# A change to a kernel

A Trainium2 kernel in raw Bass. Each change is traced through the code before it is run; then its result is given, and at the end why.

## The inputs

From the reference program:

~~~python
kernel_name = 'mk_decoder_preln_d1_seqx_r2_241b6b'
~~~

The reference program's inputs, by name, type and shape:

~~~text
x: float32 [8, 224, 512]
ctx_1024: float32 [8, 750, 512]
L0_attn_mask: int32 [2, 1024]
L0_attn_q_w: float32 [512, 512]
L0_attn_q_b: float32 [512]
L0_attn_k_w: float32 [512, 512]
L0_attn_k_b: float32 [512]
L0_attn_v_w: float32 [512, 512]
L0_attn_v_b: float32 [512]
L0_attn_out_w: float32 [512, 512]
L0_attn_out_b: float32 [512]
L0_xattn_Wq: float32 [512, 512]
L0_xattn_bq: float32 [512]
L0_xattn_Wkv: float32 [512, 1024]
L0_xattn_bkv: float32 [1024]
L0_xattn_Wo: float32 [512, 512]
L0_xattn_bo: float32 [512]
L0_ffn_Wr: float32 [8, 512]
L0_ffn_br: float32 [8]
L0_ffn_Wl1: float32 [8, 512, 2048]
L0_ffn_bl1: float32 [8, 2048]
L0_ffn_Wl2: float32 [8, 1024, 512]
L0_ffn_bl2: float32 [8, 512]
L0_ffn_biases_N: float32 [8]
~~~

## The kernel

This version passes the check below. Parts that the changes do not touch are left out, as marked.

~~~python
from contextlib import ExitStack
import numpy as np
import concourse.bass as bass
from concourse import mybir
F32 = mybir.dt.float32
F32R = mybir.dt.float32r
I32 = mybir.dt.int32
U32 = mybir.dt.uint32
ALU = mybir.AluOpType
ACT = mybir.ActivationFunctionType
AX = mybir.AxisListType
P = 128
BANK = 512
B, S, D = 8, 224, 512
# ... lines 15 to 18 left out
QR = S // 2
# ... lines 20 to 24 left out
STEPS = B * GROUPS
DMA = 16
# ... lines 27 to 31 left out
    return [(0, whole), (whole, rows)] if whole < rows else [(0, rows)]
def as_f32(ap):
# ... lines 34 to 50 stand in the diff
    def bank(self, name):
        return self.stack.enter_context(self.nc.psum_tensor(name, [P, BANK], F32))
    def sem(self, name):
        self.sems.append(self.nc.alloc_semaphore(name=name))
        return self.sems[-1]
EXPERTS, HID = 8, 1024
TILES = TOK // QR
STEP_ROWS = P
MOST_STEPS = -(-TOK // STEP_ROWS)
FIRST_TILES = 12
FIRST_STEPS = 3
FIRST_ROWS = FIRST_STEPS * STEP_ROWS
SPOTS = EXPERTS * MOST_STEPS + 1
LOOPS = (2 * TOK + FIRST_ROWS + EXPERTS * (STEP_ROWS - 1)) // STEP_ROWS // 2
MOE_STEPS = 2 * LOOPS + 4
PAIRS_AT = 2 * MOE_STEPS + 1
SPOT_AT = PAIRS_AT + 1
HCH = 4
HC = HID // HCH
def opening_phase(nc, sems, *, x, ctx, weights, biases, q, k, v, middle, w_raw, xh, k_lin_out, k_hot_out, q_rows_out, first_qk, first_ctx, ident):
    TT = 4
    N = TT * QR
# ... lines 73 to 82 left out
        table[key] = len(table)
# ... lines 84 to 135 left out
        x_loaded = [c.sem(f"p_x_loaded{i}") for i in range(2)]
# ... lines 137 to 145 left out
        t_ready = c.sem("p_t_ready")
# ... lines 147 to 159 left out
        turn = c.sem("p_turn")
# ... lines 161 to 530 left out
def middle_phase(nc, sems, *, x, ctx, middle, biases, q1, k1, v1, k2, v2, q2, x1, k_lin, k_hot, q_rows, first, second, part_max, ident):
# ... lines 532 to 562 left out
        table[key] = len(table)
    for s in range(STEPS):
        for hh in range(4):
# ... lines 566 to 591 left out
        note(prod_at, "q", B - 1, m)
# ... lines 593 to 599 stand in the diff
        cT_lo.append(c.sb("m_cT_lo", [P, KT, CN], F32R))
# ... lines 601 to 604 left out
        out_bias = c.sb("m_out_bias", [P, D])
# ... lines 606 to 617 left out
        xh = c.sb("m_xh", [QR, 2, D])
# ... lines 619 to 639 left out
        x_loaded = c.sem("m_x_loaded")
        xb_ready = c.sem("m_xb_ready")
# ... lines 642 to 646 left out
        t_ready = c.sem("m_t_ready")
# ... lines 648 to 657 left out
        sum_done = c.sem("m_sum_done")
        pv_done = c.sem("m_pv_done")
# ... lines 660 to 673 left out
        turn = c.sem("m_turn")
# ... lines 675 to 782 left out
                def add_out_bias(b):
                    pool.wait_ge(x_loaded, (b + 1) * DMA)
                    pool.tensor_tensor(xh[:, :, :], xh[:, :, :], out_bias[0:QR, :].unsqueeze(1).broadcast_to([QR, 2, D]),
                                       ALU.add).then_inc(xb_ready, 1)
# ... lines 787 to 1085 left out
                def normalise(s):
                    dve.wait_ge(pv_done, s + 1)
                    if s:
                        dve.wait_ge(osplit_ready, s)
                    dve.reciprocal(o_f[:, :], or_bank[:, S:2 * S]).then_inc(rinv_ready, 1)
                    dve.wait_ge(rinv_ready, s + 1)
                    dve.tensor_tensor(o_f[:, :], or_bank[:, 0:S], o_f[:, :], ALU.mult).then_inc(of_ready, 1)
# ... lines 1093 to 1176 left out
def cross_phase(nc, sems, *, q, k, v, x1, k_lin, k_hot, q_rows, first, second, third, w_out, b_out, w_route, b_route, choice_bias, x2, h_out, own_rows, first_h, routing, places, experts, signals, part_max, w1, w2, ident):
# ... lines 1178 to 1187 left out
    z, pick, mask, before = routing
    rows, x_row, table, table_sb = places["rows"], places["x_row"], places["table"], places["table_sb"]
    w1_raw, w2_raw, w1_hi, w1_lo = (experts[n] for n in ("w1_raw", "w2_raw", "w1_hi", "w1_lo"))
    w2_hi, xT_hi, xT_lo = experts["w2_hi"], experts["xT_hi"], experts["xT_lo"]
    GOES = {20: (0, 8), 28: (8, FIRST_TILES)}
    RANKED = {20: 3, 28: 2}
    MOST = 8
    STORING = 25
# ... lines 1196 to 1199 left out
        table[key] = len(table)
    for hh in range(4):
# ... lines 1202 to 1204 left out
        for hh in range(4):
# ... lines 1206 to 1228 left out
    with Core(nc, sems) as c:
# ... lines 1230 to 1237 left out
        prob = [c.sb("a_prob0", [CR, 4, NK, S])]
# ... lines 1239 to 1248 left out
        out_bias = c.sb("a_out_bias", [P, D])
        xh = [c.sb("a_xh", [QR, 2, D]), rows[0:QR, 2:4, :]]
# ... lines 1251 to 1264 left out
        one = c.sb("a_one", [QR, 1])
# ... lines 1266 to 1276 left out
        place = [c.sb(f"a_place{go}", [QR, 2, t1 - t0], U32) for go, (t0, t1) in enumerate(GOES.values())]
        entry = [c.sb(f"a_entry{go}", [QR, 2, t1 - t0, 2]) for go, (t0, t1) in enumerate(GOES.values())]
# ... lines 1279 to 1304 left out
        w_loaded = c.sem("a_w_loaded")
        small_loaded = c.sem("a_small_loaded")
# ... lines 1307 to 1312 stand in the diff
        s_free = c.sem("a_s_free")
        st_ready = c.sem("a_st_ready")
        st_free = c.sem("a_st_free")
        max_ready = c.sem("a_max_ready")
        sum_done = c.sem("a_sum_done")
        pv_done = c.sem("a_pv_done")
        rinv_ready = c.sem("a_rinv_ready")
        of_ready = c.sem("a_of_ready")
# ... lines 1321 to 1330 left out
        turn = c.sem("a_turn")
        chosen = c.sem("a_chosen")
        exp_in, exp_out = c.sem("a_exp_in"), c.sem("a_exp_out")
        entries_ready, entries_stored = c.sem("a_entries_ready"), c.sem("a_entries_stored")
        table_loaded, rows_ready = c.sem("a_table_loaded"), c.sem("a_rows_ready")
        zeros_ready, zeros_stored = c.sem("a_zeros_ready"), c.sem("a_zeros_stored")
        w1_loaded, w2_loaded, row_loaded = signals["w1_loaded"], signals["w2_loaded"], signals["x_loaded"]
        w1hi_ready, w1_ready, x_row_ready = signals["w1hi_ready"], signals["w1_ready"], signals["x_row_ready"]
        w2hi_ready, t_ready, xhi_ready, t_free = signals["w2hi_ready"], signals["t_ready"], signals["xhi_ready"], signals["t_free"]
        def batch_at(s, phase):
            return (s - 4 - phase) // 4 if s >= 4 + phase and s % 4 == phase else None
        def sums_before(s):
            return 4 * s + 4 * min(s, STORING)
        with nc.Block() as block:
            @block.sync
            def _(sp):
# ... lines 1347 to 1401 left out
                sp.dma_start(out_bias[:, :], b_out.partition_broadcast(P)).then_inc(bias_loaded, DMA)
                for s in range(STEPS):
# ... lines 1404 to 1408 left out
                    if s == SLOTS:
                        sp.wait_ge(zeros_ready, 1)
                        sp.sem_inc(turn, 1)
                        for own in own_rows:
                            sp.dma_start(own, places["zeros"][:, :]).then_inc(zeros_stored, DMA)
                        sp.dma_start(table.rearrange("(p n) c -> p (n c)", p=P), places["zeros"][:, 0:2 * SPOTS]).then_inc(zeros_stored, DMA)
                    if STEPS - SLOTS <= s < STEPS - 1:
                        load_expert(s)
                    if batch_at(s, 1) is not None:
# ... lines 1418 to 1423 stand in the diff
                sp.wait_ge(h_stored, B * DMA)
                sp.wait_ge(zeros_stored, 3 * DMA)
            @block.gpsimd
            def _(pool):
# ... lines 1428 to 1432 left out
                def load_x(b):
                    if b >= 2:
                        pool.wait_ge(st_ready, st_at["h", b - 2, 1] + 1)
                        pool.wait_ge(h_stored, (b - 1) * DMA)
                        pool.sem_inc(turn, 1)
                    elif b:
                        pool.wait_ge(w_ready, KT)
                        pool.sem_inc(turn, 1)
                    pool.dma_start(xh[b % 2][:, :, :], x1[S * b:S * b + S, :].rearrange(rows2, p=QR)).then_inc(x_loaded, DMA)
                def add_out_bias(b):
                    pool.wait_ge(x_loaded, (b + 1) * DMA)
                    pool.tensor_tensor(xh[b % 2][:, :, :], xh[b % 2][:, :, :], out_bias[0:QR, :].unsqueeze(1).broadcast_to([QR, 2, D]),
                                       ALU.add).then_inc(xb_ready, 1)
                def sums(s):
                    w = s % 2
                    if s >= 2:
                        pool.wait_ge(pv_done, s - 1)
                    for hh in range(4):
                        pool.wait_ge(st_free, st_at["s", s, hh, 1] + 1)
                        pool.tensor_tensor(part_sum[w][:, hh, :, :], prob[w][:, hh, 0:2, :], prob[w][:, hh, 2:4, :], ALU.add).then_inc(sum_done, 1)
                        if s < STORING:
                            pool.wait_ge(st_free, st_at["s", s, hh, 2] + 1)
                            pool.wait_ge(sum_done, sums_before(s) + 2 * hh + 1)
                            pool.tensor_tensor(part_sum[w][:, hh, :, :], part_sum[w][:, hh, :, :], prob[w][:, hh, 4:6, :], ALU.add).then_inc(sum_done, 1)
# ... lines 1457 to 1464 left out
                def place_constants():
# ... lines 1466 to 1472 left out
                    then(pool.memset(places["earlier"][:, :], 1.0))
                    then(pool.memset(places["lower"][:, :, :], 1.0))
                    later_only(places["earlier"][:, :], [[1, QR]], -1)
                    later_only(places["lower"][:, :, :], [[1, EXPERTS + 1], [-1, EXPERTS]], 0)
                    numbers(places["token"][:, :], [[QR, TILES]], STEP_ROWS, 1)
                    numbers(places["own_row"][:, :], [[0, 1]], 0, 1)
# ... lines 1479 to 1494 stand in the diff
                                            bass.IndirectOffsetOnAxis(ap=x_row[:, st:st + 1], axis=0)).then_inc(row_loaded[st], DMA)
                exact = dict(allow_small_or_imprecise_dtypes=True)
# ... lines 1497 to 1510 left out
                place_constants()
                sums(0)
# ... lines 1513 to 1523 stand in the diff
                        load_x(0)
                    if s == 3:
                        pool.wait_ge(bias_loaded, DMA)
                        add_out_bias(0)
                    if s == 4:
                        load_x(1)
                    if batch_at(s, 2) is not None and batch_at(s, 2) + 2 < B:
                        load_x(batch_at(s, 2) + 2)
# ... lines 1532 to 1543 stand in the diff
            def _(pe):
# ... lines 1545 to 1797 left out
            def _(dve):
# ... lines 1799 to 1822 left out
                def normalise(s):
                    bank = or_bank[s % 2]
                    dve.wait_ge(pv_done, s + 1)
                    if s:
                        dve.wait_ge(of_ready, s)
                    dve.reciprocal(rinv[:, :], bank[:, S:2 * S]).then_inc(rinv_ready, 1)
                    dve.wait_ge(rinv_ready, s + 1)
                    if s:
                        dve.wait_ge(osplit_ready, s)
# ... lines 1832 to 1838 stand in the diff
                    dve.wait_ge(s_ready, at + 1)
                    dve.tensor_tensor(x_new[:, t, :], s_bank[at % SB][0:QR, :], xh[b % 2][:, t, :], ALU.add).then_inc(s_free, 1)
# ... lines 1841 to 1847 left out
                def hidden(b, tiles=(0, 1)):
# ... lines 1849 to 1852 left out
                    for t in tiles:
                        dve.tensor_scalar(xh[b % 2][:, t, :], x_new[:, t, :], mv[:, t, 0:1], rstd[:, t:t + 1], ALU.subtract, ALU.mult).then_inc(h_ready, 1)
                def scores_done(b):
                    at = s_at["route", b]
                    dve.wait_ge(s_ready, at + 1)
                    dve.tensor_tensor(z[:, 2 * b:2 * b + 2, :], s_bank[at % SB][0:QR, 0:2 * EXPERTS].rearrange("p (t e) -> p t e", t=2),
                                      r_bias[:, :].unsqueeze(1).broadcast_to([QR, 2, EXPERTS]), ALU.add).then_inc(s_free, 1)
                def choose(b0, b1, part):
                    t0, n = 2 * b0, 2 * (b1 - b0)
# ... lines 1862 to 1884 left out
                def slots(s, part):
# ... lines 1886 to 1934 left out
                def split_w1(q):
                    dve.wait_ge(w1hi_ready, q + 1)
                    dve.tensor_tensor(w1_lo[q][:, :, :, :], w1_raw[:, q, :, :, :], as_f32(w1_hi[q][:, :, :, :]), ALU.subtract).then_inc(w1_ready, 1)
# ... lines 1938 to 1943 left out
                for s in range(-1, STEPS):
                    for hh in range(4):
# ... lines 1946 to 1984 left out
                        if hh % 2 == 0 and batch_at(s, 1) is not None:
                            residual(batch_at(s, 1), hh // 2)
                            if hh == 2:
# ... lines 1988 to 1994 stand in the diff
                        if s in (20, 28) and hh < 2:
                            choose((s - 12) // 4, (s - 12) // 4 + 2, hh + 3)
                        if (s, hh) == (20, 3):
                            slots(20, 0)
                        if s == 28 and hh >= 2:
# ... lines 2000 to 2024 stand in the diff
                    choose(B - 1, B, part)
                dve.wait_ge(xhi_ready, 1)
                dve.tensor_tensor(xT_lo[:, 0, :, :], or_bank[1][:, :].rearrange("p (k n) -> p k n", k=KT), as_f32(xT_hi[:, 0, :, :]), ALU.subtract).then_inc(t_free, 1)
def moe_phase(nc, sems, *, routing, places, experts, signals, h, w1, w2, b1, b2, ident, out):
    N = TILES - FIRST_TILES
    TE = [QR, N, EXPERTS]
    HT = HC // P
    z, pick, mask, before = routing
    rows, x_row, table, table_sb = places["rows"], places["x_row"], places["table"], places["table_sb"]
    own_row, zeros = places["own_row"], places["zeros"]
# ... lines 2035 to 2041 stand in the diff
        y_row = c.sb("e_y_row", [P, 2], U32)
        y_weight = c.sb("e_y_weight", [P, 2])
        b1_row = c.sb("e_b1_row", [P, 2, 2, HID])
        b2_row = c.sb("e_b2_row", [P, 2, D])
        zmax = c.sb("d_zmax", [QR, N])
# ... lines 2047 to 2065 left out
        place = c.sb("d_place", [QR, 2, N], U32)
        entry = c.sb("d_entry", [QR, 2, N, 2])
        past = c.sb("d_past", [1, MOE_STEPS, EXPERTS])
        past_steps = c.sb("d_past_steps", [1, MOE_STEPS, EXPERTS])
        expert_f = c.sb("d_expert_f", [1, MOE_STEPS])
        expert_of = c.sb("d_expert_of", [1, MOE_STEPS])
# ... lines 2072 to 2077 stand in the diff
        g_hi = c.sb("e_g_hi", [P, 2, HT, P], F32R)
        g_lo = c.sb("e_g_lo", [P, 2, HT, P], F32R)
# ... lines 2080 to 2082 left out
        y_bank = [c.bank(f"e_y_bank{i}") for i in range(2)]
# ... lines 2084 to 2087 left out
        entries_ready, entries_stored = c.sem("d_entries_ready"), c.sem("d_entries_stored")
        table_loaded = c.sem("d_table_loaded")
        w1_loaded, w2_loaded, x_loaded = signals["w1_loaded"], signals["w2_loaded"], signals["x_loaded"]
        w1hi_ready, w1_ready, x_row_ready = signals["w1hi_ready"], signals["w1_ready"], signals["x_row_ready"]
        w2hi_ready, t_ready, xhi_ready, t_free = signals["w2hi_ready"], signals["t_ready"], signals["xhi_ready"], signals["t_free"]
        c.sems += w1_loaded + w2_loaded + x_loaded + [w1hi_ready, w1_ready, x_row_ready, w2hi_ready, t_ready, xhi_ready, t_free]
        b1_loaded = [c.sem(f"e_b1_loaded{i}") for i in range(2)]
        b2_loaded = [c.sem(f"e_b2_loaded{i}") for i in range(2)]
# ... lines 2096 to 2104 left out
        y_ready = c.sem("e_y_ready")
        y_stored = [c.sem(f"e_y_stored{i}") for i in range(2)]
# ... lines 2107 to 2113 stand in the diff
        def use(i, k, n):
            return i + (k + n) // 2 + 1
        def pairs_of(engine):
            return engine.value_load(step_table[0:1, PAIRS_AT:PAIRS_AT + 1], min_val=1, max_val=LOOPS)
        def is_other(engine, st):
            return engine.value_load(step_table[0:1, bass.ds(st + MOE_STEPS, 1)], min_val=0, max_val=1)
        def load_b1(engine, expert, slot):
            engine.dma_start(b1_row[:, slot, :, :], b1[bass.ds(expert, 1), :].rearrange("o (h n) -> (o h) n", h=2).partition_broadcast(P)).then_inc(b1_loaded[slot], DMA)
        def load_b2(engine, expert, slot):
            engine.dma_start(b2_row[:, slot, :], b2[bass.ds(expert, 1), :].rearrange("o d -> (o d)").partition_broadcast(P)).then_inc(b2_loaded[slot], DMA)
        def run(engine, step):
            pairs = pairs_of(engine)
# ... lines 2126 to 2129 left out
        with nc.Block() as block:
            @block.sync
            def _(sp):
# ... lines 2133 to 2139 left out
                def w1_slot(st, q):
                    sp.wait_ge(w1_ready, st * HCH + q + 1)
                    sp.sem_inc(slot_turn, 1)
                def w2_slot(st, q):
                    sp.wait_ge(w2_ready, st * HCH + q + 1)
                    sp.sem_inc(slot_turn, 1)
                def load(st, expert):
                    for q in range(HCH):
# ... lines 2148 to 2150 left out
                        load_w2(expert, q)
                def keep(st):
                    for q in range(HCH):
                        w1_slot(st, q)
                        sp.sem_inc(w1_loaded[q], 2 * DMA)
                        w2_slot(st, q)
# ... lines 2157 to 2179 stand in the diff
            @block.tensor
            def _(pe):
                def turn(st, slot, uses):
                    pe.wait_ge(x_loaded[slot], uses * DMA)
# ... lines 2184 to 2186 left out
                    last.then_inc(t_ready, 1)
                def up(st, q, slot):
                    pe.wait_ge(w1_ready, st * HCH + q + HCH + 1)
# ... lines 2190 to 2216 left out
                def step(st, i, k):
                    turn(st + 1, (k + 1) % 2, use(i, k, 1))
                    for q in range(HCH):
                        n = (q + 2) // HCH
                        up(*ahead(st, q, 2), (k + n) % 2)
                        turn_gated(*ahead(st, q, 1))
                        down(st, q, k % 2)
# ... lines 2224 to 2238 left out
            def _(act):
# ... lines 2240 to 2250 left out
                def split_w1(st, q):
                    act.wait_ge(w1_loaded[q], (st + 1) * (2 * DMA))
                    act.wait_ge(up_ready, st * HCH + q + 1)
                    act.activation(w1_hi[q][:, :, :, :], w1_raw[:, q, :, :, :], ACT.Copy).then_inc(w1hi_ready, 1)
                def split_w2(st, q):
                    act.wait_ge(w2_loaded[q], (st + 1) * DMA)
                    act.wait_ge(down_done, st * HCH + q + 1)
                    act.activation(w2_hi[:, q, :, :], w2_raw[:, q, :, :], ACT.Copy).then_inc(w2hi_ready, 1)
# ... lines 2259 to 2263 left out
                def same_weights(st, q):
                    pass_on(w1hi_ready, st + 1, q)
                    silu(*ahead(st, q, 2))
                    if q:
                        pass_on(w2hi_ready, st + 1, q - 1)
                    if q == HCH - 1:
                        pass_on(w2hi_ready, st + 1, q)
                def step(st, i, k):
                    j = k % 2
                    if k:
                        other = is_other(act, st + 1)
                    later = expert_of(st + 2)
                    for q in range(HCH):
                        gated_hi(*ahead(st, q, 1))
                        if k:
                            with act.If(other > 0):
                                split_w1(st + 1, q)
                                silu(*ahead(st, q, 2))
                                if q:
                                    split_w2(st + 1, q - 1)
                                if q == HCH - 1:
                                    split_w2(st + 1, q)
                            with act.Else():
                                same_weights(st, q)
                        else:
                            same_weights(st, q)
                        if q == 0:
# ... lines 2291 to 2302 stand in the diff
                act.wait_ge(table_ready, 1)
                step(0, 0, 0)
                run(act, step)
                pairs = pairs_of(act)
# ... lines 2307 to 2313 stand in the diff
                def split_w2(st, q):
                    pool.wait_ge(w2hi_ready, st * HCH + q + 1)
                    pool.tensor_tensor(w2_lo[:, q, :, :], w2_raw[:, q, :, :], as_f32(w2_hi[:, q, :, :]),
                                       ALU.subtract).then_inc(w2_ready, 1)
                def spot_of(st):
                    if isinstance(st, int):
                        return st
                    return pool.value_load(step_table[0:1, bass.ds(st + SPOT_AT, 1)], min_val=0, max_val=SPOTS - 1)
                def fetch(st, slot):
                    pool.tensor_copy(x_row[:, slot:slot + 1], table_sb[:, bass.ds(spot_of(st), 1), 0]).then_inc(x_row_ready, 1)
                    pool.wait_ge(x_row_ready, st + 1)
                    pool.sem_inc(fetch_turn, 1)
                    pool.indirect_dma_start(x_in[:, slot, :], None, h,
# ... lines 2327 to 2333 stand in the diff
                    pool.indirect_dma_start(out, bass.IndirectOffsetOnAxis(ap=y_row[:, j:j + 1], axis=0), y_sb[:, j, :], None,
                                            compute_op=ALU.add).then_inc(y_stored[j], DMA)
                def same_weights(st):
                    for q in range(HCH):
# ... lines 2338 to 2363 stand in the diff
                    pool.tensor_copy(y_row[:, j:j + 1], own_row[:, :]).then_inc(own_ready, 1)
                pool.wait_ge(own_ready, 2)
                for j in range(2):
                    if j:
                        pool.wait_ge(y_stored[0], DMA)
                    pool.sem_inc(fetch_turn, 1)
                    pool.indirect_dma_start(out, bass.IndirectOffsetOnAxis(ap=y_row[:, j:j + 1], axis=0), zeros[:, :], None,
                                            compute_op=ALU.add).then_inc(y_stored[j], DMA)
# ... lines 2372 to 2392 stand in the diff
                def turn(st, slot):
                    dve.wait_ge(xhi_ready, st + 1)
                    dve.tensor_tensor(xT_lo[:, slot, :, :], t_bank[slot][:, :].rearrange("p (k n) -> p k n", k=KT),
                                      as_f32(xT_hi[:, slot, :, :]), ALU.subtract).then_inc(t_free, 1)
                def split_w1(st, q):
                    dve.wait_ge(w1hi_ready, st * HCH + q + 1)
                    dve.tensor_tensor(w1_lo[q][:, :, :, :], w1_raw[:, q, :, :, :], as_f32(w1_hi[q][:, :, :, :]),
                                      ALU.subtract).then_inc(w1_ready, 1)
# ... lines 2401 to 2406 left out
                def multiply(st, q):
                    dve.wait_ge(gate_ready, st * HCH + q + 1)
                    dve.wait_ge(gT_ready, st * HCH + q + 1)
                    dve.tensor_tensor(g_sb[:, q % 2, :], gate[:, q % 2, :], u_sb[:, q % 2, 1, :], ALU.mult).then_inc(g_done, 1)
# ... lines 2411 to 2414 left out
                def same_weights(st, q):
                    dve.wait_ge(w1hi_ready, st * HCH + q + 1)
                    dve.wait_ge(w1_ready, st * HCH + q + HCH)
                    dve.sem_inc(w1_ready, 1)
                def split_w2(q):
                    dve.wait_ge(w2hi_ready, q + 1)
                    dve.tensor_tensor(w2_lo[:, q, :, :], w2_raw[:, q, :, :], as_f32(w2_hi[:, q, :, :]), ALU.subtract).then_inc(w2_ready, 1)
                def quarter(st, i, k, q, other):
# ... lines 2423 to 2428 left out
                    else:
                        with dve.If(other > 0):
                            split_w1(st + 1, q)
                        with dve.Else():
                            same_weights(st + 1, q)
                    if q == 0:
                        turn(st + 1, (k + 1) % 2)
                def finish(st, i, k):
# ... lines 2437 to 2444 stand in the diff
                        quarter(st, i, k, q, other)
                    finish(st, i, k)
# ... lines 2447 to 2450 left out
                dve.sem_inc(y_ready, 2)
# ... lines 2452 to 2456 left out
                def over_e(a):
                    return a.unsqueeze(2).broadcast_to(TE)
# ... lines 2459 to 2471 stand in the diff
                    dve.tensor_copy(step_table[:, 0:MOE_STEPS], expert_of[:, :])
                    dve.memset(step_table[:, MOE_STEPS:MOE_STEPS + 1], 1)
                    then(dve.memset(step_table[:, 2 * MOE_STEPS:PAIRS_AT], 0))
# ... lines 2475 to 2482 stand in the diff
                    then(dve.tensor_copy(step_table[:, SPOT_AT:SPOT_AT + MOE_STEPS], step_in[:, :]))
                    dve.sem_inc(table_ready, 1)
                def slots():
                    then(dve.tensor_tensor(row[:, :, :], rank.rearrange("p (t e) -> p t e", e=EXPERTS), places["first_slot"][:, :].unsqueeze(1).broadcast_to(TE), ALU.add))
                    for j in range(2):
                        then(dve.tensor_tensor(prod[:, :, :], row[:, :, :], pick[j][:, FIRST_TILES:TILES, :], ALU.mult))
                        then(dve.tensor_reduce(slot_f[:, j, :], prod[:, :, :], AX.X, ALU.add))
                    then(dve.tensor_copy(slot_n[:, :, :], slot_f[:, :, :]))
                    then(dve.tensor_scalar(spot_n[:, :, :], slot_n[:, :, :], STEP_ROWS.bit_length() - 1, None, ALU.logical_shift_right))
                    then(dve.tensor_copy(spot_f[:, :, :], spot_n[:, :, :]))
                    then(dve.scalar_tensor_tensor(lane_f[:, :, :], spot_f[:, :, :], -float(STEP_ROWS), slot_f[:, :, :], ALU.mult, ALU.add))
                    then(dve.scalar_tensor_tensor(place_f[:, :, :], lane_f[:, :, :], float(SPOTS), spot_f[:, :, :], ALU.mult, ALU.add))
                    then(dve.tensor_copy(place[:, :, :], place_f[:, :, :]))
                    then(dve.tensor_tensor(entry[:, :, :, 0], places["token"][:, FIRST_TILES:TILES].unsqueeze(1).broadcast_to([QR, 2, N]), lane_f[:, :, :], ALU.subtract))
                def weights():
# ... lines 2498 to 2506 left out
                    then(dve.tensor_tensor(entry[:, :, :, 1], val[:, :, :], vinv[:, :].unsqueeze(1).broadcast_to([QR, 2, N]), ALU.mult))
                    dve.sem_inc(entries_ready, 1)
                less_max()
# ... lines 2510 to 2520 stand in the diff
                    if q == 0:
                        weights()
# ... lines 2523 to 2531 stand in the diff
         ["L0_ffn_" + n for n in ("Wr", "br", "Wl1", "bl1", "Wl2", "bl2", "biases_N")]
def build(nc, d, out):
# ... lines 2534 to 2539 left out
    v1, x1 = (scratch(n, [TOK, D]) for n in ("v1", "x1"))
    k_lin, k_hot, q_rows = scratch("k_lin", [GROUPS, 4, 4, CTX]), scratch("k_hot", [4, 4, CTX]), scratch("q_rows", [4, 4, S])
# ... lines 2542 to 2548 stand in the diff
                   [sems.enter_context(nc.sbuf_tensor(f"r_pick{j}", [QR, TILES, EXPERTS], F32)) for j in range(2)],
                   sems.enter_context(nc.sbuf_tensor("r_mask", [QR, TILES, EXPERTS], F32)),
                   sems.enter_context(nc.sbuf_tensor("r_before", [QR, TILES + 1, EXPERTS], F32)))
        part_max = sems.enter_context(nc.sbuf_tensor("part_max", [QR, 2, 4, 2, 2], F32))
        with ExitStack() as three:
            with ExitStack() as early:
                w_raw = early.enter_context(nc.sbuf_tensor("p_w_raw", [P, 2, KT, D], F32))
                xh = early.enter_context(nc.sbuf_tensor("p_xh", [QR, 2, 4, D], F32))
# ... lines 2557 to 2561 left out
            with ExitStack() as both:
# ... lines 2563 to 2566 left out
                opening_phase(nc, sems, x=x, ctx=ctx, ident=ident, middle=middle, w_raw=w_raw, xh=xh, q=q1, k=k1, v=v1, first_qk=step_parts(first), first_ctx=chunk_parts(second), k_lin_out=k_lin, k_hot_out=k_hot, q_rows_out=q_rows,
# ... lines 2568 to 2570 left out
                middle_phase(nc, sems, x=x, ctx=ctx, ident=ident, middle=middle, q1=q1, k1=k1, v1=v1, k2=k2, v2=v2, q2=q2, x1=x1,
# ... lines 2572 to 2574 left out
            lasting = lambda name, shape, dt=F32: three.enter_context(nc.sbuf_tensor(name, shape, dt))
            places = {"table": table, "rows": lasting("l_rows", [P, 4, D]), "x_row": lasting("l_x_row", [P, 2], U32),
# ... lines 2577 to 2590 left out
                       "x_loaded": [sem(f"e_x_loaded{i}") for i in range(2)], "w1hi_ready": sem("e_w1hi_ready"),
                       "w1_ready": sem("e_w1_ready"), "x_row_ready": sem("e_x_row_ready"),
# ... lines 2593 to 2611 left out
~~~

## The check

Each version is built for the chip and then run in the instruction-level simulator with its race detector on. The run must end, and the outputs must be finite and agree with the reference within bounds. A version can fail by a data race, a semaphore race, a deadlock, NaN or inf, wrong values, a read of memory that it has not written, or a refusal by the build. The simulator fills memory that was never written with NaN and refuses most reads of bytes that still belong to an earlier tile. The race detector takes semaphore waits and drains, with what follows from them, as order. Queue order serves between TensorE's matmuls and transposes, except in the row-tile case below; on another engine it does not order a compute instruction's write after an earlier compute instruction's read, whatever the distance. It also counts as data races, when nothing orders them, two engines on one PSUM bank and 32-partition quadrant, reads included; two matmuls from different row tiles of one tiling mode into one bank and quadrant; and two Pool instructions in which different Q7 cores both read or both write the same 16 partitions, the cores being counted from each operand's start partition. A wait on an engine's compute instruction covers its earlier compute instructions. Most reads of SBUF or PSUM bytes last written under another tensor's name are refused, padding included.

## Change 1, to the kernel above

~~~diff
--- before.py
+++ after.py
@@ -34,17 +34,25 @@
     return ap.bitcast(F32)
 def slope(h):
     return float(np.float32(2.0 ** (-8.0 * (h + 1) / HEADS)))
+class Lasting(ExitStack):
+    def __init__(self):
+        super().__init__()
+        self.semaphores = []
 class Core:
-    def __init__(self, nc, sems):
+    def __init__(self, nc, sems, clears=False):
         self.nc = nc
         self.stack = ExitStack()
-        self.sems = []
+        self.lasting = sems
+        self.sems = sems.semaphores
+        self.clears = clears
     def __enter__(self):
         self.stack.__enter__()
         return self
     def __exit__(self, *a):
-        self.nc.clear_and_free_semaphores(self.sems)
-        self.nc.all_engine_barrier()
+        if self.clears:
+            self.nc.clear_and_free_semaphores(self.sems)
+            self.nc.all_engine_barrier()
+            self.lasting.semaphores = []
         return self.stack.__exit__(*a)
     def sb(self, name, shape, dt=F32):
         return self.stack.enter_context(self.nc.sbuf_tensor(name, shape, dt))
@@ -593,7 +601,7 @@
     turns = list(turn_at)
     split_at = {key: n for n, key in enumerate(key for key in turns if key[0] != "max")}
     hi_at = {key: n for n, key in enumerate(key for key in prod_at if key[0] == "q" or (key[0] == "ctx" and key[2] < KT))}
-    with Core(nc, sems) as c:
+    with Core(nc, sems, clears=True) as c:
         assert CHUNKS % 2 == 0
         cT_hi, cT_lo = ([part] for part in chunk_parts(second))
         cT_hi.append(c.sb("m_cT_hi", [P, KT, CN], F32R))
@@ -1307,6 +1315,7 @@
         bias_loaded = c.sem("a_bias_loaded")
         x_loaded = c.sem("a_x_loaded")
         xb_ready = c.sem("a_xb_ready")
+        last_xb_ready = c.sem("a_last_xb_ready")
         whi_ready = c.sem("a_whi_ready")
         w_ready = c.sem("a_w_ready")
         s_ready = c.sem("a_s_ready")
@@ -1418,6 +1427,9 @@
                         store_x2(batch_at(s, 1))
                     if batch_at(s, 2) is not None:
                         store_h(batch_at(s, 2))
+                sp.wait_ge(entries_stored, 2 * FIRST_TILES * DMA)
+                sp.sem_inc(turn, 1)
+                sp.dma_start(table_sb[:, 0:FIRST_STEPS, :], table.rearrange("(p n) c -> p n c", p=P)[:, 0:FIRST_STEPS, :]).then_inc(table_loaded, DMA)
                 store_x2(B - 1)
                 store_h(B - 1)
                 sp.wait_ge(x2_stored, B * DMA)
@@ -1479,16 +1491,14 @@
                     numbers(places["first_slot"][:, :], [[MOST_STEPS * STEP_ROWS, EXPERTS]], 0, 0)
                     numbers(places["iota_m"][:, :, :], [[0, EXPERTS], [STEP_ROWS, MOST_STEPS]], 0, 0)
                     numbers(places["iota_s"][:, :, :], [[1, MOE_STEPS], [0, EXPERTS]], 0, 0)
-                def store_entries(go, t0, t1):
+                def store_entries(go, n0, n1):
                     pool.wait_ge(entries_ready, go + 1)
-                    if go == 0 and t0 == 0:
+                    if go == 0 and n0 == 0:
                         pool.wait_ge(zeros_stored, 3 * DMA)
                     pool.sem_inc(turn, 1)
-                    for t in range(t0, t1):
-                        for j in range(2):
-                            pool.indirect_dma_start(table, bass.IndirectOffsetOnAxis(ap=place[go][:, j, t:t + 1], axis=0), entry[go][:, j, t, :], None).then_inc(entries_stored, DMA)
+                    for t, j in (divmod(n, 2) for n in range(n0, n1)):
+                        pool.indirect_dma_start(table, bass.IndirectOffsetOnAxis(ap=place[go][:, j, t:t + 1], axis=0), entry[go][:, j, t, :], None).then_inc(entries_stored, DMA)
                 def fetch(st):
-                    pool.tensor_copy(x_row[:, st:st + 1], table_sb[:, st, 0:1]).then_inc(x_row_ready, 1)
                     pool.wait_ge(x_row_ready, st + 1)
                     pool.sem_inc(turn, 1)
                     pool.indirect_dma_start(rows[:, st, :], None, first_h,
@@ -1513,11 +1523,8 @@
                 for s in range(STEPS):
                     if s + 1 < STEPS:
                         sums(s + 1)
-                    if s == STEPS - 2:
-                        pool.wait_ge(entries_stored, 2 * FIRST_TILES * DMA)
-                        pool.sem_inc(turn, 1)
-                        pool.dma_start(table_sb[:, 0:FIRST_STEPS, :], table.rearrange("(p n) c -> p n c", p=P)[:, 0:FIRST_STEPS, :]).then_inc(table_loaded, DMA)
-                        add_out_bias(B - 1)
+                    if s == STORING + 4:
+                        store_entries(1, 0, 2)
                     if s:
                         split_o(s - 1)
                     if s == 2:
@@ -1532,12 +1539,13 @@
                     if batch_at(s, 1) is not None and batch_at(s, 1) + 2 < B:
                         add_out_bias(batch_at(s, 1) + 1)
                     if STORING <= s < STORING + 4:
-                        store_entries(0, 2 * (s - STORING), 2 * (s - STORING) + 2)
-                    if s == STORING + 4:
-                        store_entries(1, 0, FIRST_TILES - 8)
+                        store_entries(0, 4 * (s - STORING), 4 * (s - STORING) + 4)
+                    if s == STEPS - 2:
+                        store_entries(1, 2, 7)
+                store_entries(1, 7, 8)
                 split_o(STEPS - 1)
+                pool.drain()
                 pool.wait_ge(h_stored, FIRST_TILES // 2 * DMA)
-                pool.wait_ge(rows_ready, 1)
                 for st in range(2):
                     fetch(st)
             @block.tensor
@@ -1832,7 +1840,10 @@
                     dve.tensor_tensor(o_f[:, :], bank[:, 0:S], rinv[:, :], ALU.mult).then_inc(of_ready, 1)
                 def residual(b, t):
                     if t == 0:
-                        dve.wait_ge(xb_ready, b + 1)
+                        if b < B - 1:
+                            dve.wait_ge(xb_ready, b + 1)
+                        else:
+                            dve.wait_ge(last_xb_ready, 1)
                         if b:
                             dve.wait_ge(x2_stored, b * DMA)
                     at = s_at["out", b, t]
@@ -1988,7 +1999,7 @@
                                 moments(batch_at(s, 1))
                         if hh % 2 == 0 and batch_at(s, 2) is not None:
                             hidden(batch_at(s, 2), (hh // 2,))
-                        if hh == 0 and batch_at(s, 3) is not None:
+                        if hh == 0 and batch_at(s, 3) is not None and s < STEPS - 1:
                             scores_done(batch_at(s, 3))
                         if s in (19, 27) and hh:
                             choose((s - 11) // 4, (s - 11) // 4 + 2, hh - 1)
@@ -2000,25 +2011,35 @@
                             slots(28, hh - 2)
                     if s + 2 < STEPS:
                         row_maxima(s + 2)
-                    if s >= 1:
+                    if 1 <= s < STEPS - 1:
                         normalise(s - 1)
                     if s == 11:
                         dve.wait_ge(const_ready, 1)
                     if s == 28:
                         slots(28, 2)
+                dve.wait_ge(x_loaded, B * DMA)
+                dve.wait_ge(sum_done, sums_before(STEPS))
+                dve.tensor_tensor(xh[1][:, :, :], xh[1][:, :, :], out_bias[0:QR, :].unsqueeze(1).broadcast_to([QR, 2, D]),
+                                  ALU.add).then_inc(last_xb_ready, 1)
+                dve.sem_inc(w1_ready, HCH)
+                for q in range(2):
+                    split_w1(q)
+                normalise(STEPS - 2)
                 normalise(STEPS - 1)
+                scores_done(B - 2)
                 for part in range(5):
                     choose(B - 2, B - 1, part)
-                dve.sem_inc(w1_ready, HCH)
-                split_w1(0)
-                dve.wait_ge(table_loaded, DMA)
-                dve.tensor_tensor(table_sb[:, 0:FIRST_STEPS, 0], table_sb[:, 0:FIRST_STEPS, 0],
-                                  places["own_row"][:, :].broadcast_to([P, FIRST_STEPS]), ALU.add).then_inc(rows_ready, 1)
                 for t in range(2):
                     residual(B - 1, t)
                 moments(B - 1)
                 hidden(B - 1)
-                for q in range(1, HCH):
+                dve.wait_ge(table_loaded, DMA)
+                dve.tensor_tensor(table_sb[:, 0:FIRST_STEPS, 0], table_sb[:, 0:FIRST_STEPS, 0],
+                                  places["own_row"][:, :].broadcast_to([P, FIRST_STEPS]), ALU.add).then_inc(rows_ready, 1)
+                dve.wait_ge(rows_ready, 1)
+                for st in range(2):
+                    dve.tensor_copy(x_row[:, st:st + 1], table_sb[:, st, 0:1]).then_inc(x_row_ready, 1)
+                for q in range(2, HCH):
                     split_w1(q)
                 scores_done(B - 1)
                 for part in range(5):
@@ -2035,7 +2056,7 @@
     w1_raw, w2_raw, w1_hi, w1_lo = (experts[n] for n in ("w1_raw", "w2_raw", "w1_hi", "w1_lo"))
     w2_hi, xT_hi, xT_lo = experts["w2_hi"], experts["xT_hi"], experts["xT_lo"]
     x_in, y_sb = rows[:, 0:2, :], rows[:, 2:4, :]
-    with Core(nc, sems) as c:
+    with Core(nc, sems, clears=True) as c:
         c.sb("e_split_space", [P, 2 * HCH * KT * 2 * HC + HCH * HT * D + 2 * 2 * KT * P])
         w2_lo = c.sb("e_w2_lo", [P, HCH, HT, D], F32R)
         step_table = c.sb("e_step_table", [1, SPOT_AT + MOE_STEPS], I32)
@@ -2072,6 +2093,7 @@
         begun = c.sb("d_begun", [1, MOE_STEPS])
         step_in = c.sb("d_step_in", [1, MOE_STEPS])
         pairs_i = c.sb("d_pairs_i", [1, 1], I32)
+        one = c.sb("e_one", [QR, 1])
         u_sb = c.sb("e_u_sb", [P, 2, 2, HC])
         gate = c.sb("e_gate", [P, 2, HC])
         g_sb = c.sb("e_g_sb", [P, 2, HC])
@@ -2107,7 +2129,7 @@
         slot_turn = c.sem("e_slot_turn")
         fetch_turn = c.sem("e_fetch_turn")
         own_ready = c.sem("e_own_ready")
-        y_row_ready, yw_ready = c.sem("e_y_row_ready"), c.sem("e_yw_ready")
+        y_row_ready, b2w_ready = c.sem("e_y_row_ready"), c.sem("e_b2w_ready")
         table_ready, rows_ready = c.sem("e_table_ready"), c.sem("e_rows_ready")
         def ahead(st, q, n):
             return (st + (q + n) // HCH, (q + n) % HCH)
@@ -2157,23 +2179,29 @@
                         sp.sem_inc(w2_loaded[q], DMA)
                 def expert_of(st):
                     return sp.value_load(step_table[0:1, bass.ds(st, 1)], min_val=0, max_val=EXPERTS - 1)
-                def step(st):
+                def step(st, k):
                     expert = expert_of(st + 1)
                     other = is_other(sp, st + 1)
                     with sp.If(other > 0):
                         load(st + 1, expert)
                     with sp.Else():
                         keep(st + 1)
+                    sp.wait_ge(y_ready, st + 2)
+                    sp.sem_inc(slot_turn, 1)
+                    load_b2(sp, expert, (k + 1) % 2)
                 for slot in range(2):
                     load_b1(sp, 0, slot)
                     load_b2(sp, 0, slot)
                 keep(1)
+                sp.wait_ge(entries_stored, 2 * N * DMA)
+                sp.sem_inc(slot_turn, 1)
+                sp.dma_start(table_sb[:, FIRST_STEPS:SPOTS, :], table.rearrange("(p n) c -> p n c", p=P)[:, FIRST_STEPS:SPOTS, :]).then_inc(table_loaded, DMA)
                 sp.wait_ge(table_ready, 1)
                 pairs = pairs_of(sp)
                 with sp.Fori(0, LOOPS) as i:
                     with sp.If(i < pairs):
                         for k in (1, 2):
-                            step(i * 2 + k)
+                            step(i * 2 + k, k)
                 for j in range(2):
                     sp.wait_ge(y_stored[j], (pairs + 2 - j) * DMA)
                     sp.sem_inc(slot_turn, 1)
@@ -2291,12 +2319,13 @@
                             turn(st + 1, 1 - j)
                         if q == 1:
                             load_b1(act, later, j)
-                    act.wait_ge(y_ready, st + 3)
-                    act.wait_ge(y_row_ready, st * 2 + 2)
-                    act.activation(y_sb[:, j, :], y_sb[:, j, :], ACT.Copy, scale=y_weight[:, j:j + 1]).then_inc(yw_ready, 1)
-                    load_b2(act, later, j)
+                        if q == 2:
+                            act.wait_ge(b2_loaded[j], use(i, k, 0) * DMA)
+                            act.wait_ge(y_row_ready, st * 2 + 2)
+                            act.activation(b2_row[:, j, :], b2_row[:, j, :], ACT.Copy, scale=y_weight[:, j:j + 1]).then_inc(b2w_ready, 1)
                 act.wait_ge(exp_in, 1)
                 act.activation(e[:, :, :], zs[:, :, :], ACT.Exp).then_inc(exp_out, 1)
+                act.activation(one[:, :], places["first_slot"][:, 0:1], ACT.Silu)
                 silu(0, 0)
                 gated_hi(0, 0)
                 silu(0, 1)
@@ -2307,7 +2336,7 @@
                 for j in range(2):
                     act.wait_ge(b1_loaded[j], (pairs + 2 - j) * DMA)
                     act.sem_inc(slot_turn, 1)
-                    act.wait_ge(b2_loaded[j], (pairs + 2 - j) * DMA)
+                    act.wait_ge(b2_loaded[j], (pairs + 1) * DMA)
                     act.sem_inc(slot_turn, 1)
             @block.gpsimd
             def _(pool):
@@ -2327,7 +2356,7 @@
                                             bass.IndirectOffsetOnAxis(ap=x_row[:, slot:slot + 1], axis=0)).then_inc(x_loaded[slot], DMA)
                 def add_rows(st, i, k):
                     j = k % 2
-                    pool.wait_ge(yw_ready, st + 1)
+                    pool.wait_ge(y_ready, st + 3)
                     pool.wait_ge(y_row_ready, st * 2 + 2)
                     pool.wait_ge(y_stored[1 - j], use(i, k, 1) * DMA)
                     pool.sem_inc(fetch_turn, 1)
@@ -2338,26 +2367,25 @@
                         pool.wait_ge(w2hi_ready, st * HCH + q + 1)
                         pool.wait_ge(w2_ready, st * HCH + q + HCH)
                         pool.sem_inc(w2_ready, 1)
-                def step(st, i, k):
+                def rows_and_weights(st, i, k):
                     j = k % 2
-                    if k:
-                        pool.wait_ge(t_ready, st + 2)
-                        pool.sem_inc(fetch_turn, 1)
-                        fetch(st + 2, j)
                     pool.wait_ge(y_stored[j], use(i, k, 0) * DMA)
                     pool.sem_inc(fetch_turn, 1)
                     spot = spot_of(st)
                     pool.tensor_copy(y_row[:, j:j + 1], table_sb[:, bass.ds(spot, 1), 0]).then_inc(y_row_ready, 1)
                     pool.tensor_copy(y_weight[:, j:j + 1], table_sb[:, bass.ds(spot, 1), 1]).then_inc(y_row_ready, 1)
-                    if k:
-                        other = is_other(pool, st + 1)
-                        with pool.If(other > 0):
-                            for q in range(HCH):
-                                split_w2(st + 1, q)
-                        with pool.Else():
-                            same_weights(st + 1)
-                    else:
-                        same_weights(1)
+                def step(st, i, k):
+                    pool.wait_ge(t_ready, st + 2)
+                    pool.sem_inc(fetch_turn, 1)
+                    fetch(st + 2, k % 2)
+                    rows_and_weights(st, i, k)
+                    other = is_other(pool, st + 1)
+                    with pool.If(other > 0):
+                        for q in range(HCH):
+                            split_w2(st + 1, q)
+                    with pool.Else():
+                        same_weights(st + 1)
+                        pool.drain()
                     add_rows(st, i, k)
                 pool.sem_inc(w2_ready, HCH)
                 for j in range(2):
@@ -2372,21 +2400,26 @@
                 pool.wait_ge(t_ready, 2)
                 pool.sem_inc(fetch_turn, 1)
                 fetch(2, 0)
+                rows_and_weights(0, 0, 0)
                 pool.wait_ge(entries_ready, 1)
                 pool.sem_inc(fetch_turn, 1)
                 for t in range(N):
                     for j in range(2):
                         pool.indirect_dma_start(table, bass.IndirectOffsetOnAxis(ap=place[:, j, t:t + 1], axis=0), entry[:, j, t, :], None).then_inc(entries_stored, DMA)
-                pool.wait_ge(entries_stored, 2 * N * DMA)
-                pool.sem_inc(fetch_turn, 1)
-                pool.dma_start(table_sb[:, FIRST_STEPS:SPOTS, :], table.rearrange("(p n) c -> p n c", p=P)[:, FIRST_STEPS:SPOTS, :]).then_inc(table_loaded, DMA)
-                step(0, 0, 0)
+                same_weights(1)
+                add_rows(0, 0, 0)
+                pool.wait_ge(table_loaded, DMA)
+                pool.tensor_tensor(table_sb[:, FIRST_STEPS:SPOTS, 0], table_sb[:, FIRST_STEPS:SPOTS, 0],
+                                   own_row[:, :].broadcast_to([P, SPOTS - FIRST_STEPS]), ALU.add).then_inc(rows_ready, 1)
                 pool.wait_ge(rows_ready, 1)
                 pool.wait_ge(table_ready, 1)
                 run(pool, step)
                 pairs = pairs_of(pool)
                 for j in range(2):
                     pool.wait_ge(x_loaded[j], (pairs + 2 - j) * DMA)
+                    pool.sem_inc(fetch_turn, 1)
+                for j in range(2):
+                    pool.wait_ge(y_stored[j], (pairs + 2 - j) * DMA)
                     pool.sem_inc(fetch_turn, 1)
             @block.vector
             def _(dve):
@@ -2437,8 +2470,8 @@
                     j = k % 2
                     dve.wait_ge(down_done, (st + 2) * HCH)
                     dve.wait_ge(y_stored[j], use(i, k, 0) * DMA)
-                    dve.wait_ge(b2_loaded[j], use(i, k, 0) * DMA)
-                    dve.tensor_tensor(y_sb[:, j, :], y_bank[j][:, :], b2_row[:, j, :], ALU.add).then_inc(y_ready, 1)
+                    dve.wait_ge(b2w_ready, st + 1)
+                    dve.scalar_tensor_tensor(y_sb[:, j, :], y_bank[j][:, :], y_weight[:, j:j + 1], b2_row[:, j, :], ALU.mult, ALU.add).then_inc(y_ready, 1)
                 def step(st, i, k):
                     other = is_other(dve, st + 1)
                     for q in range(HCH):
@@ -2459,13 +2492,13 @@
                 def less_max():
                     then(dve.tensor_reduce(zmax[:, :], z[:, FIRST_TILES:TILES, :], AX.X, ALU.max))
                     dve.tensor_tensor(zs[:, :, :], z[:, FIRST_TILES:TILES, :], over_e(zmax[:, :]), ALU.subtract).then_inc(exp_in, 1)
+                SE = [1, MOE_STEPS, EXPERTS]
                 def step_numbers():
                     dve.wait_ge(rank_ready, 1)
                     then(dve.tensor_tensor(over[:, :, :], total.unsqueeze(2).broadcast_to([P, EXPERTS, MOST_STEPS]), places["iota_m"][:, :, :], ALU.is_gt))
                     then(dve.tensor_reduce(n_steps[:, :], over[:, :, :], AX.X, ALU.add))
                     then(dve.tensor_tensor(steps_before[:, :, :], n_steps[:, :].unsqueeze(1).broadcast_to([P, EXPERTS + 1, EXPERTS]), places["lower"][:, :, :], ALU.mult))
                     then(dve.tensor_reduce(begin[:, :], steps_before[:, :, :], AX.X, ALU.add))
-                    SE = [1, MOE_STEPS, EXPERTS]
                     then(dve.tensor_tensor(past[:, :, :], places["iota_s"][:, :, :], begin[0:1, 1:EXPERTS + 1].unsqueeze(1).broadcast_to(SE), ALU.is_ge))
                     then(dve.tensor_reduce(expert_f[:, :], past[:, :, :], AX.X, ALU.add))
                     then(dve.tensor_scalar(expert_of[:, :], expert_f[:, :], float(EXPERTS - 1), None, ALU.min))
@@ -2475,8 +2508,10 @@
                     then(dve.tensor_tensor(step_table[:, MOE_STEPS + 1:2 * MOE_STEPS], expert_of[:, 1:MOE_STEPS], expert_of[:, 0:MOE_STEPS - 1], ALU.not_equal))
                     then(dve.tensor_copy(pairs_i[:, :], begin[0:1, EXPERTS:EXPERTS + 1]))
                     then(dve.tensor_scalar(step_table[:, PAIRS_AT:PAIRS_AT + 1], pairs_i[:, :], 1, None, ALU.logical_shift_right))
+                def begun_steps():
                     then(dve.tensor_tensor(past_steps[:, :, :], past[:, :, :], n_steps[0:1, :].unsqueeze(1).broadcast_to(SE), ALU.mult))
                     then(dve.tensor_reduce(begun[:, :], past_steps[:, :, :], AX.X, ALU.add))
+                def spots():
                     then(dve.tensor_tensor(step_in[:, :], places["iota_s"][:, :, 0], begun[:, :], ALU.subtract))
                     then(dve.scalar_tensor_tensor(step_in[:, :], expert_f[:, :], float(MOST_STEPS), step_in[:, :], ALU.mult, ALU.add))
                     then(dve.tensor_scalar(step_in[:, :], step_in[:, :], float(SPOTS - 1), None, ALU.min))
@@ -2510,11 +2545,13 @@
                 split_w2(0)
                 step_numbers()
                 add_bias(0, 0, 0, 1)
+                begun_steps()
                 multiply(0, 0)
-                slots()
+                spots()
                 add_bias(0, 1, 0, 1)
                 gated_lo(0, 0)
                 multiply(0, 1)
+                slots()
                 split_w2(1)
                 for q in range(HCH):
                     quarter(0, 0, 0, q, None)
@@ -2523,9 +2560,6 @@
                     if q < 2:
                         split_w2(q + 2)
                 finish(0, 0, 0)
-                dve.wait_ge(table_loaded, DMA)
-                dve.tensor_tensor(table_sb[:, FIRST_STEPS:SPOTS, 0], table_sb[:, FIRST_STEPS:SPOTS, 0],
-                                  own_row[:, :].broadcast_to([P, SPOTS - FIRST_STEPS]), ALU.add).then_inc(rows_ready, 1)
                 run(dve, step)
 INPUTS = ["x", "ctx_1024"] + ["L0_attn_" + n for n in ("q_w", "q_b", "k_w", "k_b", "v_w", "v_b", "out_w", "out_b")] + \
          ["L0_xattn_" + n for n in ("Wq", "bq", "Wkv", "bkv", "Wo", "bo")] + \
@@ -2542,7 +2576,7 @@
     h = scratch("h_moe", [TOK + STEP_ROWS, D])
     table = scratch("place_table", [STEP_ROWS * SPOTS, 2])
     a, c, f = "L0_attn_", "L0_xattn_", "L0_ffn_"
-    with ExitStack() as sems:
+    with Lasting() as sems:
         ident = sems.enter_context(nc.sbuf_tensor("ident", [P, P], F32))
         constants(nc, sems, ident)
         routing = (sems.enter_context(nc.sbuf_tensor("r_z", [QR, TILES, EXPERTS], F32)),
~~~

### Trace

1. The hunks in order.
- `Lasting` and `Core`: semaphores go into one shared list, and only `clears=True` clears it.
- `middle_phase` and `moe_phase` are the clearing phases.
- Cross adds `last_xb_ready`.
- Cross SP now issues the `table_sb[:, 0:FIRST_STEPS, :]` load.
- Cross Pool: `store_entries` is counted in (t, j) pairs. The `x_row` copy leaves `fetch`, `add_out_bias(B - 1)` leaves, and a drain is added.
- Cross DVE: it takes the last bias add. `split_w1(0)` and `split_w1(1)` run earlier, `normalise(STEPS - 2)` and `scores_done(B - 2)` run later, and the `x_row` copies arrive.
- MoE: b2 loads move to SP, and ACT scales `b2_row` instead of `y_sb`.
- MoE: `finish` becomes a fused multiply-add, and `rows_and_weights` is split out.
- MoE: the table load goes to SP and its own-row add to Pool. `begun_steps`/`spots`/`slots` are reordered, a dummy Silu is added, and final waits are changed.

2. Semaphore lifetime. Could a semaphore be cleared twice, or missed? `self.sems = sems.semaphores` binds the opening and middle phases to one list. The middle exit clears it and sets `self.lasting.semaphores = []`. Cross then binds the new list and MoE binds the same one. `c.sems += w1_loaded + ...` extends it in place once. The prefixes p_, m_, a_, d_ and e_ differ. Of the 256 semaphores on the core some are reserved; each pair of phases prints under that, though some declarations are left out. Opening and cross lose the explicit barrier after the clear, but that clear is gone too, and each phase's work sits in an `nc.Block()`. Its end is builder behaviour that the printed lines do not show to be weaker.

3. Entry stores. Is any pair lost? go 0: s = 25 gives 0..4, s = 26 gives 4..8, s = 28 gives 12..16, so 16 pairs over 8 tiles. go 1: s = 29 gives (0,2), s = 30 gives (2,7), the tail gives (7,8), so 8 pairs over 4 tiles. The total is 24 DMAs, or 384, which equals `2 * FIRST_TILES * DMA`. `entries_ready` for go 1 comes from `weights(28, 3)` on DVE in its iteration 29. Before that DVE needs `normalise(27)`, which rests on older split_o work and not on the `split_o(28)` that now follows the store. No cycle.

4. The table load on SP. It waits for 384, then loads, then goes to `store_x2(B - 1)`. The Pool tail `store_entries(1, 7, 8)` follows `split_o(30)`, which needs DVE `normalise(30)`. DVE waits on `table_loaded` only after `hidden(B - 1)`, well past both normalises, and none of those needs SP's last stores. The cycle does not form.

5. The last bias add on DVE. Sum count: 4*32 + 4*25 = 228. Pool makes 4 per step plus 4 more for s < 25, also 228. `sums(31)` is issued at Pool iteration 30 and waits `pv_done` 30. DVE has done `normalise(29)` in its loop, so bank 1 is free for PV(31). Is `out_bias` ordered for DVE? It has no `bias_loaded` wait there, but Pool's wait at s == 3 precedes the sums whose completion DVE awaits. `x_loaded` at B*DMA covers `xh[1]`, loaded at s = 26. Pool's last `add_out_bias` is batch 6, and `residual` for batch 7 waits `last_xb_ready`.

6. Moved DVE pieces. `scores_done(6)` leaves s = 31. Batch 7's residual follows it, so among the printed calls the `s_free` increments stay in order; iteration 31 has phase 3 only. `split_w1(0)` and `split_w1(1)` now precede `normalise(30)` and `choose(6)`. They need `w1hi_ready` 1 and 2 from ACT. Does ACT place those splits after an operation that depends on `normalise(30)` or on `choose(6)`? The ACT and PE lines are left out, as is where `w1_lo` lies relative to attention buffers. This stays open; no printed line shows a fault.

7. `x_row` on DVE. The add to `table_sb` increments `rows_ready`, DVE waits for 1, then copies two columns to U32 with `x_row_ready` 1 and 2. Pool's `fetch(0)` and `fetch(1)` wait for 1 and 2. In MoE `fetch(2, 0)` makes 3 and waits for 3. `own_row` is covered by DVE's `sum_done` wait, since Pool calls `place_constants()` before `sums(0)`.

8. b2 in MoE. SP step(1) waits `y_ready >= 3`. The initial 2 plus finish(0) is 3, so slot 0's reader is done, and it loads step 2's bias into slot (1+1)%2 = 0. SP step(2) waits 4, meaning finish(1), and loads slot 1 for step 3. ACT waits use(0,2,0) = 2 for step 2 and use(1,1,0) = 2 for step 3, matching the loads. Each slot gets 1 + pairs loads, so the final `(pairs + 1) * DMA` is right for both.

9. Arithmetic and operands. Before: (y + b2)*w. Now: y*w + (b2*w). `scalar_tensor_tensor` reads one PSUM tensor, one SBUF tensor and a [P, 1] scalar, which keeps to the PSUM page's limit of one PSUM tensor input for VectorE. `b2w_ready >= st + 1` orders ACT's in-place write. It also orders `y_weight`, since ACT waited `y_row_ready` 2st+2. Pool rewrites `y_weight` at st+2 only after `add_rows(st)`, which waited finish(st) by `y_ready` st+3.

10. Could ACT at q == 2 hang? It needs Pool's `rows_and_weights(st)`, after `add_rows(st-1)`, after finish(st-1). That finish needs down(st-1, 3), turn_gated(st, 0) and silu(st, 0), all fed by ACT's step st-1. For st = 0 the rows are copied before Pool's `entries_ready` wait, from spot 0, loaded in cross. It moves forward.

11. MoE table. DVE fills entries, Pool stores them, and SP waits 2*N*DMA after `keep(1)`, which needs `w1_ready` and `w2_ready` up to 8; DVE's splits supply those. Pool then waits `table_loaded`, adds `own_row`, and waits `rows_ready` before `run`. Earlier Pool reads touch spots 0 and 2, below FIRST_STEPS = 3, so they are disjoint from the load. `table_ready` now comes after `multiply(0, 0)`, which needs only silu(0,0); ACT issues that before its `table_ready` wait. `past` and `n_steps` are written in `step_numbers`, before `begun_steps`.

12. The dummy Silu reads `first_slot[:, 0:1]`. Its use broadcast to TE fixes QR rows, matching `one` at [QR, 1], and cross wrote it. Final `y_stored` totals: slot 0 has 1 + 1 + pairs, slot 1 has 1 + pairs, so `pairs + 2 - j` holds.

13. Weighing. Every printed count balances. The riskiest new access is SP's b2 load over a slot that ACT rewrites and DVE reads; `sp.wait_ge(y_ready, st + 2)` closes it. What remains is the earlier `split_w1` pair against unprinted ACT order and placement, where a hang would be the likely form. The forecast is a pass.

Verdict before the run: it passes the check (chance of passing: 73 in 100).

### Result

The version failed with a data race.

~~~text
RaceCondition: Single-core race (core 0)
WRITE(e_w1_lo1) without proper synchronization with prior op READ(a_prob0) which is PE instruction #6595, but this WRITE is only synchronized with PE instructions through #6594.
Prior Instruction I-14377 :  PE Matmult wait:S[a_of_ready]>=29 out=[dt.float32@a_or_bank0_set:[[512, 32], [1, 224]]] in=[dt.float32@a_prob0_set:[[5376, 125], [1, 224]], dt.float32@a_v_sb_set+1536:[[3072, 125], [1, 32]]] start_tensor_calc=True stop_tensor_calc=False tile_size=(128, 32) tile_position=(0, 0) 
Current Instruction I-16882 : DVE TensorTensor wait:S[e_w1hi_ready]>=2 out=[dt.float32r@e_w1_lo1_set:[[2048, 128], [1, 2048]]] in=[dt.float32@e_w1_raw_set+2048:[[8192, 128], [1, 2048]], dt.float32@e_w1_hi1_set:[[2048, 128], [1, 2048]]] op=AluOpType.subtract  update:S[e_w1_ready]++1
~~~

## Trying a fix

Step 6 of the trace left this open: the earlier `split_w1` pair and where `w1_lo` lies. DVE's I-16882 is `split_w1(1)` (`e_w1hi_ready` >= 2), writing `e_w1_lo1` over `a_prob0`. PE's #6595 waits `a_of_ready` >= 29, the mark of `normalise(28)`, so it is step 30's product, while DVE covers PE only through #6594. The write must follow that product. The old place after `hidden(B - 1)` also follows step 31.

~~~diff
--- before.py
+++ after.py
@@ -2023,6 +2023,5 @@
                                   ALU.add).then_inc(last_xb_ready, 1)
                 dve.sem_inc(w1_ready, HCH)
-                for q in range(2):
-                    split_w1(q)
+                split_w1(0)
                 normalise(STEPS - 2)
                 normalise(STEPS - 1)
@@ -2040,5 +2039,5 @@
                 for st in range(2):
                     dve.tensor_copy(x_row[:, st:st + 1], table_sb[:, st, 0:1]).then_inc(x_row_ready, 1)
-                for q in range(2, HCH):
+                for q in range(1, HCH):
                     split_w1(q)
                 scores_done(B - 1)
~~~

`split_w1(1)` now follows both normalises, whose `pv_done` waits reach step 31, so every product reading `a_prob0` is covered. The order q = 0 to 3 and the `w1_ready` total stay as they were. `split_w1(0)` remains early: its write raised no complaint before this message, but a later PE read of something under `e_w1_lo0`, in step 31 for instance, was not yet reached. That and faults later in the MoE phase are the main risks. Chance of passing: 64 in 100.

The patched version passed the check.

The run confirms that `split_w1(1)` came too early and that `split_w1(0)` may stay ahead of both normalises. The patch cures the race but orders more than needed: the message asks only for step 30's product, which `normalise(STEPS - 2)` already awaits. It gives up the early place of one split of two, now behind the table wait. A place directly after that normalise was not tried, the lines that would show what else `e_w1_lo0` and `e_w1_lo1` lie over are left out, and the patched version was not run on a chip.

## Why change 1 failed

The deciding rule is the check's: a DVE write over bytes that PE reads needs semaphore order. The architecture page of the Trainium skill agrees that engines run in parallel and that unsynced access to the same memory is a real hazard. Before the change, `normalise(30)` in iteration 31 waited `pv_done` >= 31, ahead of every split. A chip could therefore compute step 30 from overwritten probabilities (not run).

The trace in hindsight. Step 6 stood at the right place and raised the aliasing of `w1_lo` with attention buffers. Its only question was about ACT's order, and it left the aliasing open. Step 13 turned that into "a hang would be the likely form", though an overwrite of live attention data was the nearer risk.

What was never asked is which `pv_done` value DVE holds at the splits. Step 5 had the number: "`sums(31)` is issued at Pool iteration 30 and waits `pv_done` 30". The new loop guard makes `normalise(29)` the last one in the loop, also 30. So the products of steps 30 and 31 were both open.

The printed `c.sb("e_split_space", ...)` at the head of the MoE `Core` hinted that the split tensors lie where the cross phase's own stack lies. The exact placement is not printed. Step 13 also called the b2 load the riskiest new access. Its wait does close that load, and the split was riskier. The sum count in step 5 and the store count in step 3 hold.

To carry over. When a write into reused SBUF moves ahead of a call that also waits on another engine, work out, for each engine that uses the old bytes, the highest semaphore value still held at the new place, and compare it with that engine's last read or write of them.
